# A change to a kernel

A Trainium2 kernel in raw Bass. Each change is traced through the code before it is run; then its result is given, and at the end why.

## The inputs

From the reference program:

~~~python
kernel_name = 'mk_cond_seq_d2_seqx_r4_830f2a'
~~~

The reference program's inputs, by name, type and shape:

~~~text
x: float32 [8, 512, 256]
cond_256: float32 [8, 64]
L0_cond_attn_gamma_w: float32 [256, 64]
L0_cond_attn_beta_w: float32 [256, 64]
L0_cond_W_q: float32 [256, 256]
L0_cond_W_k: float32 [256, 256]
L0_cond_W_v: float32 [256, 256]
L0_cond_W_o: float32 [256, 256]
L0_cond_attn_alpha_w: float32 [256, 64]
L0_cond_ffn_gamma_w: float32 [256, 64]
L0_cond_ffn_beta_w: float32 [256, 64]
L0_cond_gate_w: float32 [1024, 256]
L0_cond_hidden_w: float32 [1024, 256]
L0_cond_out_w: float32 [256, 1024]
L0_cond_out_b: float32 [256]
L0_cond_ffn_alpha_w: float32 [256, 64]
L1_cond_norm_w: float32 [256, 64]
L1_cond_up_w: float32 [2048, 256]
L1_cond_down_w: float32 [256, 1024]
~~~

## The kernel

This version passes the check below. Parts that the changes do not touch are left out, as marked.

~~~python
from contextlib import ExitStack
import concourse.bass as bass
from concourse import mybir
F32 = mybir.dt.float32
F32R = mybir.dt.float32r
F16 = mybir.dt.float16
BF16 = mybir.dt.bfloat16
ALU = mybir.AluOpType
ACT = mybir.ActivationFunctionType
AX_X = mybir.AxisListType.X
P = 128
EPS = 1e-6
QUANT_EPS = 1e-5
ROUND = 12582912.0
P_SHIFT = 6.931471805599453
def build(nc, x, cond, w, out):
    B, S, D = x.shape
    C = cond.shape[1]
    F = w["gate_w"].shape[0]
    H = 16
    DH = D // H
    SCALE = (H / D) ** 0.5
    KD = D // P
    KF = F // P
    TT = S // P
    HT = P // DH
    NPART = 3
    KROWS = 6 * DH
    VW = NPART * DH + 1
    Q_PARTS = (0, 1, 2, 0, 1, 0)
    K_PARTS = (0, 0, 0, 1, 1, 2)
    NCH = 2 * KF
    HALF = S // 2
    STEPS = 2 * H
    T_SQ1, T_XN1, T_XT1, T_H1, T_HH1, T_HL1 = 1, 2, 3, 4, 5, 5
    T_QK, T_V = (7, 8, 10, 11), (12, 13)
    T_MAX = 18
    GROUP = 4
    T_TURN = [T_MAX + 2 * GROUP * (g + 1) for g in range(H // GROUP)]
    T_ST = T_MAX + 11
    T_PV = T_ST + 3
    T_OT = T_PV + STEPS + 1
    T_OP = (T_OT + 3, T_OT + 4)
    T_SQ2, T_XN2, T_XT2, T_H2, T_HH2, T_HL2 = [T_OT + n for n in (6, 7, 8, 9, 10, 10)]
    T_GH = [T_OT + 13 + n - (n > 5) for n in range(NCH)]
    T_DOWN = [t + 2 for t in T_GH]
    T_BIAS = T_OT + 17
    assert T_DOWN[-1] + 1 < 3 * STEPS
    NP_BUF = 4
    ON_DVE = [6, 8, 10, 12, 14, 24]
    N_DVE = len(ON_DVE)
    N_POOL = STEPS - N_DVE
    KINDS = ("attn_gamma_w", "attn_beta_w", "ffn_gamma_w", "ffn_beta_w", "norm_w", "attn_alpha_w", "ffn_alpha_w")
    NSC = 5
    with ExitStack() as ctx:
        def sb(name, shape, dt=F32):
            return ctx.enter_context(nc.sbuf_tensor(name, shape, dt))
        def ps(name, shape, dt=F32):
            return ctx.enter_context(nc.psum_tensor(name, shape, dt))
        def sem(name):
            return ctx.enter_context(nc.semaphore(name))
        parts_d = nc.dram_tensor("parts_d", (B, 2, NPART, D, S), BF16).ap()
        v_d = nc.dram_tensor("v_d", (B, P, TT, H, VW), BF16).ap()
        shift_d = nc.dram_tensor("shift_d", (B, NPART, H * TT, P), BF16).ap()
        alpha_d = nc.dram_tensor("alpha_d", (B, 3 * D), F32).ap()
        x2_d = nc.dram_tensor("x2_d", (B, S, D), F32).ap()
# ... lines 67 to 72 left out
        ident_bf = sb("ident_bf", [P, P], BF16)
        ones = sb("ones", [P, P], F32)
# ... lines 75 to 84 left out
        wabs = sb("wabs", [P, 1])
        wmean = sb("wmean", [P, 1])
        winv = sb("winv", [P, 1])
# ... lines 88 to 102 left out
        kst = sb("kst", [P, H, S], BF16)
# ... lines 104 to 120 left out
        wdown = vst[:, :, :, :].rearrange("p t h w -> p (t h w)")[:, 0:KF * D].rearrange("p (k n) -> p k n", n=D)
# ... lines 122 to 127 left out
        stage_q = qst[:, :, :].rearrange("p h t -> p (h t)").bitcast(F32)
        stage_k = kst[:, :, :].rearrange("p h t -> p (h t)").bitcast(F32)
        raw_qkvo = stage_q[:, 0:4 * KD * D].rearrange("p (n i) -> p n i", i=D)
        raw_out = stage_q[:, 4 * KD * D:4 * KD * D + KD * F].rearrange("p (n i) -> p n i", i=F)
        raw_gh = stage_k.rearrange("p (n i) -> p n i", i=D)
        raw_up = stage_q.rearrange("p (n i) -> p n i", i=D)
        raw_down = stage_k[:, 0:KD * F]
        tern_t = stage_k[:, KD * F:2 * KD * F]
        tern = tern_t.bitcast(BF16)[:, 0:KD * F]
        core = ps("core", [P, 4, 512])
        smb = [core[:, n, :] for n in range(2)]
        stb = [core[:, 2 + n, :] for n in range(2)]
        core_flat = core[:, :, :].rearrange("p a b -> p (a b)")
        pvb = ps("pvb", [P, 512])
        gen = [ps(f"gen{i}", [P, 512]) for i in range(3)]
        xt_bank = gen[0][:, 0:KD * P]
        down_bank = gen[1][:, 0:D]
        qt_bank = pvb[:, :].bitcast(BF16)
        XT_BANK, QK_BANK, V_BANK, OT_BANK, OP_BANK = (2, 0), (0, 1, 1, 2), (0, 2), (0, 1), (1, 2)
        Y_BANK = 2
        wbank = gen + [pvb]
        names = """past raw_load raw_up_load raw_down_load cond_load ob_load ident_set consts_set cond_t cond_tc cw_t cw_tc
        tab_mm tab_copy row_mm row_copy row_ob alpha_stored kones
        wt_t wt_hi wt_lo cur_set cur2_set
        xa_load xr_load al_load sq1 ms1 rs1 xn1 xt1 h32_1 hh1 hl1
        qk_mm qk_h qk_r qk_m qk_l v_mm v_h v_r v_m v_l parts0_st parts1_st v_st stack0_ld stack1_ld v0_ld v1_ld
        smax_mm smax shift_t shift_c shift_st shift_ld
        st_mm exp_ ph_ pl_pool pl_dve pv_mm o_sum o_rec o_norm
        o_t oh ol oproj xt_ x1_ x1b sq2 ms2 rs2 xn2 xt2 h32_2 hh2 hl2
        gh_mm tanh_ u_ a_ ah a_lo y_mm yt x2_ x2_st
        wsum wsum_mm wq_ tern tern_t_ tern_c up_t up_hi up_lo
        x2_ld0 x2_ld1 x2_ld2 x2_ld3 xr_ld0 xr_ld1 xr_ld2 xr_ld3 out_st0 out_st1 out_st2 out_st3
        sq3 ms3 rs3 xn3 xt3 h32_3 hh3 hl3 g_mm v2_mm gelu hmul amax qscale q32_ qi_ q_t q_tc d_mm final
        """.split()
        s = {n: sem(n) for n in names}
        def need(eng, name, per, b, k):
            v = b * per + k
            if isinstance(v, int) and (v <= 0 or b >= B):
                return
            eng.wait_ge(s[name], v)
        def past(eng, b):
            if not isinstance(b, int):
                eng.sem_inc(s["past"], 1)
        def need_low(eng, b, m):
            n = sum(k <= m % STEPS for k in ON_DVE)
            if m % STEPS in ON_DVE:
                need(eng, "pl_dve", N_DVE, b + m // STEPS, n)
            else:
                need(eng, "pl_pool", N_POOL, b + m // STEPS, m % STEPS + 1 - n)
        def run_pipeline(eng, iteration):
            for i in (-1, 0, 1):
                iteration(i, i >= 1, i >= 0, True)
            with eng.Fori(2, B - 1) as i:
                iteration(i, True, True, True)
            for i in (B - 1, B):
                iteration(i, True, i < B, False)
        def timeline(i, prev, here, prep):
            there = (prep, here, prev)
            def at(z, t):
                return [i + 1 - t // STEPS] if t % STEPS == z and there[t // STEPS] else []
            def stream(z, t0):
                third = next(n for n in range(3) if t0 <= z + n * STEPS < t0 + STEPS)
                return [(i + 1 - third, z + third * STEPS - t0)] if there[third] else []
            return at, stream
        L_SQ3, L_XN3, L_XT3, L_H3, L_HH3 = -3, -2, -2, -1, -1
        L_Q, L_QT, L_DOWN = 0, 1, 2
        def tiles_at(i, prev, here, nxt):
            def at(z, lag):
                n = (z - lag) // TT
                return [(i + n, (z - lag) % TT)] if (here, nxt, prev)[n] else []
            return at
        def groups(raw, rows, kchunks, dst):
            tiles = [(r, k) for k in range(kchunks) for r in range(rows)]
            return [([raw(r, k) for r, k in tiles[4 * g:4 * g + 4]],
                     [t[:, :, :].rearrange("p k n -> p (k n)")[:, 512 * g:512 * g + 512] for t in dst])
                    for g in range(len(tiles) // 4)]
        def cols(raw):
            return lambda r, k: raw[:, r, k * P:(k + 1) * P]
        WG = (groups(cols(raw_qkvo), 3 * KD, KD, wqkv)
              + groups(cols(raw_qkvo[:, 3 * KD:4 * KD, :]), KD, KD, wo)
              + groups(cols(raw_gh), 2 * KF, KD, wgh)
              + groups(cols(raw_out), KD, KF, wout))
        WG_UP = groups(cols(raw_up), 2 * KF, KD, wup)
        block = ctx.enter_context(nc.Block())
        def rows_of(t, b):
            return t[bass.ds(b, 1), :, :].rearrange("o (t p) d -> p (o t) d", p=P)
        @block.sync
        def _(sp):
            def need_sp(name, per, b, k):
                need(sp, name, per, b, k)
                past(sp, b)
            sp.dma_start(condr[:, :], cond).then_inc(s["cond_load"], 16)
            for i, n in enumerate(KINDS):
                sp.dma_start(cw[:, i, :, :], w[n].rearrange("(k p) c -> p k c", p=P)).then_inc(s["cond_load"], 16)
            sp.dma_start(obrow[:, :], w["out_b"].rearrange("(o d) -> o d", o=1).broadcast_to([B, D])).then_inc(s["ob_load"], 16)
            for i, n in enumerate(("W_q", "W_k", "W_v", "W_o")):
                sp.dma_start(raw_qkvo[:, KD * i:KD * i + KD, :], w[n].rearrange("(r p) i -> p r i", p=P)).then_inc(s["raw_load"], 16)
            for i, n in enumerate(("gate_w", "hidden_w")):
                sp.dma_start(raw_gh[:, KF * i:KF * i + KF, :], w[n].rearrange("(r p) i -> p r i", p=P)).then_inc(s["raw_load"], 16)
            sp.dma_start(raw_out, w["out_w"].rearrange("(r p) i -> p r i", p=P)).then_inc(s["raw_load"], 16)
            sp.wait_ge(s["row_ob"], 1)
            sp.dma_start(alpha_d, arow[:, :]).then_inc(s["alpha_stored"], 16)
            sp.wait_ge(s["alpha_stored"], 16)
            def stack(b, tile):
                for n in range(2):
                    need_sp(f"parts{n}_st", 16 * KD, b, 16 * (tile + 1))
                need_sp("st_mm", 2 * STEPS, b - 1, HT * 4 * (tile + 1))
                for st, which, parts in ((qst, 0, Q_PARTS), (kst, 1, K_PARTS)):
                    for g, part in enumerate(parts):
                        sp.dma_start(st[g * DH:(g + 1) * DH, tile * HT:(tile + 1) * HT, :],
# ... lines 238 to 252 left out
            def store_parts(b, j):
                need_sp("qk_l", 2 * KD, b, j + 1)
                sp.dma_start(parts_d[bass.ds(b, 1), j % 2, :, (j // 2) * P:(j // 2 + 1) * P, :].rearrange("o n p t -> p (o n) t"),
                             qk3[:, j % 2, :, :]).then_inc(s[f"parts{j % 2}_st"], 16)
            def store_x2(b):
                need_sp("x2_", 2, b, 2)
                sp.dma_start(rows_of(x2_d, b), x1[:, :, :]).then_inc(s["x2_st"], 16)
            def iteration(i, prev, here, prep):
                last, nxt = i - 1, i + 1
                if not here and prev:
                    sp.wait_ge(s["st_mm"], 2 * STEPS * B)
                    sp.dma_start(raw_down.rearrange("p (r i) -> p r i", i=F), w["down_w"].rearrange("(r p) i -> p r i", p=P)).then_inc(s["raw_down_load"], 16)
                    sp.dma_start(raw_up, w["up_w"].rearrange("(r p) i -> p r i", p=P)).then_inc(s["raw_up_load"], 16)
                if prep:
                    need_sp("sq1", TT, nxt, 0)
                    need_sp("xn1", TT, nxt, 0)
                    sp.dma_start(xa[:, :, :], rows_of(x, nxt)).then_inc(s["xa_load"], 16)
                if not isinstance(i, int) or i >= 2:
                    store_x2(i - 2)
                if prev:
                    need_sp("x1_", 2, last, 0)
                    sp.dma_start(xr[:, :, :], rows_of(x, last)).then_inc(s["xr_load"], 16)
                    need_sp("yt", 2, last, 0)
                    need_sp("x1b", 1, last, 0)
                    sp.dma_start(al[:, :], alpha_d[bass.ds(last, 1), :].broadcast_to([P, 3 * D])).then_inc(s["al_load"], 16)
                if here:
                    v_load(i, 1)
                    shift(i, 1)
                if prep:
                    store_parts(nxt, 0)
                    store_parts(nxt, 1)
                if here:
                    shift(i, 2)
                if prep:
                    store_parts(nxt, 2)
                    store_parts(nxt, 3)
                    if isinstance(i, int) and i == -1:
                        sp.wait_ge(s["wt_hi"], len(WG))
                        sp.wait_ge(s["wt_lo"], len(WG))
                    stack(nxt, 0)
                    need_sp("v_l", TT // 2, nxt, TT // 2)
                    sp.dma_start(v_d[bass.ds(nxt, 1), :, :, :, :].rearrange("o p t h w -> p (o t h w)"), v3[:, :, :, :]).then_inc(s["v_st"], 16)
                    v_load(nxt, 0)
                if here:
                    shift(i, 3)
                if prep:
                    shift(nxt, 0)
                    stack(nxt, 1)
                if prev and not here:
                    store_x2(last)
            run_pipeline(sp, iteration)
            sp.wait_ge(s["x2_st"], 16 * B)
            def tile_of(t, b, n):
                return t[bass.ds(b, 1), n * P:(n + 1) * P, :].rearrange("o p d -> p (o d)")
# ... lines 307 to 321 left out
        @block.gpsimd
        def _(pool):
            pool.memset(ident[:, :], 0.0).then_inc(s["ident_set"], 1)
            pool.memset(ident_bf[:, :], 0.0).then_inc(s["ident_set"], 1)
            pool.wait_ge(s["ident_set"], 2)
            for m in (ident, ident_bf):
                pool.affine_select(out=m[:, :], in_=m[:, :], compare_op=ALU.not_equal, fill=1.0, base=0,
                                   pattern=[[-1, P]], channel_multiplier=1).then_inc(s["ident_set"], 1)
            pool.memset(ones[:, :], 1.0).then_inc(s["consts_set"], 1)
            pool.memset(half_pow[:, :], -0.5).then_inc(s["consts_set"], 1)
            pool.memset(v3[:, :, :, VW - 1:VW], 1.0).then_inc(s["consts_set"], 1)
            pool.wait_ge(s["consts_set"], 3)
            pool.wait_ge(s["wt_lo"], len(WG))
            pool.memset(kst[KROWS:KROWS + NPART, :, :], 1.0).then_inc(s["kones"], 1)
            pool.wait_ge(s["kones"], 1)
            def rstd(b, i):
                need(pool, f"sq{i}", TT, b, TT)
                past(pool, b)
                st = stat[:, i % 2]
                pool.tensor_scalar(st[:, 1, :], st[:, 0, :], 1.0 / D, EPS, ALU.mult, ALU.add).then_inc(s[f"ms{i}"], 1)
                need(pool, f"ms{i}", 1, b, 1)
                pool.tensor_tensor(st[:, 2, :], st[:, 1, :], half_pow[:, :], ALU.pow).then_inc(s[f"rs{i}"], 1)
            def h_lo(b, i, h):
                for k in range(KD):
                    need(pool, f"hh{i}", KD, b, k + 1)
                    pool.tensor_tensor(h[1][:, k, :], h32[:, k, :], h[0][:, k, :].bitcast(F32), ALU.subtract).then_inc(s[f"hl{i}"], 1)
            def low(b, m):
                need(pool, "ph_", STEPS, b, m + 1)
                need(pool, "pv_mm", STEPS, b, m + 1 - NP_BUF)
                pool.tensor_tensor(pl[:, m % NP_BUF, :], p32[:, m % NP_BUF, :], ph[:, m % NP_BUF, :], ALU.subtract).then_inc(s["pl_pool"], 1)
            def qk_parts(b, j):
                need(pool, "qk_m", 2 * KD, b, j + 1)
                pool.tensor_tensor(qk3[:, j % 2, 2, :], rest[j], qk3[:, j % 2, 1, :], ALU.subtract).then_inc(s["qk_l"], 1)
            def v_parts(b, j):
                need(pool, "v_m", TT // 2, b, j + 1)
                res = rest[2 + j].rearrange("p (t h d) -> p t h d", t=2, h=H)
                pool.tensor_tensor(v3[:, 2 * j:2 * j + 2, :, 2 * DH:3 * DH], res, v3[:, 2 * j:2 * j + 2, :, DH:2 * DH], ALU.subtract).then_inc(s["v_l"], 1)
            def bias(b):
                need(pool, "xn2", TT, b, TT)
                need(pool, "al_load", 16, b, 16)
                pool.tensor_tensor(x1[:, :, :], x1[:, :, :], al[:, 2 * D:3 * D].unsqueeze(1).broadcast_to([P, TT, D]), ALU.add).then_inc(s["x1b"], 1)
            def a_low(b, n):
                need(pool, "ah", NCH, b, n + 1)
                need(pool, "y_mm", NCH, b, n - 1)
                pool.tensor_tensor(a2[1][:, n % 2, :], a32[:, n % 2, :], a2[0][:, n % 2, :].bitcast(F32), ALU.subtract).then_inc(s["a_lo"], 1)
            def iteration(i, *there):
                at, stream = timeline(i, *there)
                for z in range(STEPS):
                    for b in at(z, T_SQ1):
                        rstd(b, 1)
                    for b in at(z, T_SQ2):
                        rstd(b, 2)
                    for n, t in enumerate(T_GH):
                        for b in at(z, t + 2):
                            a_low(b, n)
                    for b in at(z, T_HL1):
                        h_lo(b, 1, hp)
                    for b in at(z, T_HL2):
                        h_lo(b, 2, hs)
                    for j, t in enumerate(T_QK):
                        for b in at(z, t + 2):
                            qk_parts(b, j)
                    for j, t in enumerate(T_V):
                        for b in at(z, t + 2):
                            v_parts(b, j)
                    for b, m in stream(z, T_ST + 1):
                        if m not in ON_DVE:
                            low(b, m)
                    for b in at(z, T_BIAS):
                        bias(b)
            run_pipeline(pool, iteration)
            def rstd_b(b, t):
                need(pool, "sq3", TT, b, t + 1)
                past(pool, b)
                pool.tensor_scalar(stat[:, 0, 1, t:t + 1], stat[:, 0, 0, t:t + 1], 1.0 / D, EPS, ALU.mult, ALU.add).then_inc(s["ms3"], 1)
                need(pool, "ms3", TT, b, t + 1)
                pool.tensor_tensor(stat[:, 0, 2, t:t + 1], stat[:, 0, 1, t:t + 1], half_pow[:, 0:1], ALU.pow).then_inc(s["rs3"], 1)
            def h_lo_b(b, t):
                need(pool, "hh3", TT, b, t + 1)
                a = slice(t * P, (t + 1) * P)
                pool.tensor_tensor(hs[1][:, :, a], h32[:, :, a], hs[0][:, :, a].bitcast(F32), ALU.subtract).then_inc(s["hl3"], 1)
            def integers(b, t):
                need(pool, "q32_", TT, b, t + 1)
                need(pool, "q_t", TT, b, t - 1)
                past(pool, b)
                pool.tensor_scalar(qi[t % 2], q32[t % 2], -ROUND, 1.0, ALU.add, ALU.mult).then_inc(s["qi_"], 1)
            def iteration_b(i, *there):
                at = tiles_at(i, *there)
# ... lines 410 to 418 left out
        def _(act):
            def split_hi(gs, t_sem, hi_sem, lo_sem):
                for g, (_, dst) in enumerate(gs):
                    act.wait_ge(s[t_sem], g + 1)
                    act.copy(dst[0], wbank[g % 4][:, :]).then_inc(s[hi_sem], 1)
            split_hi(WG, "wt_t", "wt_hi", "wt_lo")
            def squares(b, i, src):
                for t in range(TT):
                    act.activation(xn[:, t, :], src[:, t, :], ACT.Square, accum_out=stat[:, i % 2, 0, t:t + 1]).then_inc(s[f"sq{i}"], 1)
            def h_hi(b, i, h):
                for k in range(KD):
                    need(act, f"h32_{i}", KD, b, k + 1)
                    act.copy(h[0][:, k, :], h32[:, k, :]).then_inc(s[f"hh{i}"], 1)
# ... lines 432 to 437 left out
            def high(b, m):
                need(act, "exp_", 2 * STEPS, b, 2 * m + 2)
                need(act, "pv_mm", STEPS, b, m + 1 - NP_BUF)
                act.copy(ph[:, m % NP_BUF, :], p32[:, m % NP_BUF, :]).then_inc(s["ph_"], 1)
# ... lines 442 to 447 left out
            def a_high(b, n):
                need(act, "a_", NCH, b, n + 1)
                need(act, "y_mm", NCH, b, n - 1)
                act.copy(a2[0][:, n % 2, :], a32[:, n % 2, :]).then_inc(s["ah"], 1)
            def qk_high(b, j):
                need(act, "qk_mm", 2 * KD, b, j + 1)
                need(act, f"parts{j % 2}_st", 16 * KD, b, 16 * (j // 2))
                act.copy(qk3[:, j % 2, 0, :], gen[QK_BANK[j]][:, :]).then_inc(s["qk_h"], 1)
            def v_high(b, j):
                need(act, "v_mm", TT // 2, b, j + 1)
                need(act, "v_st", 16, b, 0)
                act.copy(v3[:, 2 * j:2 * j + 2, :, 0:DH], gen[V_BANK[j]][:, :].rearrange("p (t h d) -> p t h d", t=2, h=H)).then_inc(s["v_h"], 1)
            def qk_middle(b, j):
                need(act, "qk_r", 2 * KD, b, j + 1)
                act.copy(qk3[:, j % 2, 1, :], rest[j]).then_inc(s["qk_m"], 1)
            def v_middle(b, j):
                need(act, "v_r", TT // 2, b, j + 1)
                act.copy(v3[:, 2 * j:2 * j + 2, :, DH:2 * DH], rest[2 + j].rearrange("p (t h d) -> p t h d", t=2, h=H)).then_inc(s["v_m"], 1)
            def o_high(b):
                need(act, "gh_mm", NCH, b, 0)
                for k in range(KD):
                    need(act, "o_t", KD, b, k + 1)
                    act.copy(hs[0][:, k, :], gen[OT_BANK[k]][:, :]).then_inc(s["oh"], 1)
            def iteration(i, *there):
                at, stream = timeline(i, *there)
                for z in range(STEPS):
                    for j, t in enumerate(T_QK):
                        for b in at(z, t + 1):
                            qk_high(b, j)
                    for j, t in enumerate(T_V):
                        for b in at(z, t + 1):
                            v_high(b, j)
                    for b in at(z, T_OT + 1):
                        o_high(b)
                    for n, t in enumerate(T_GH):
                        for b in at(z, t + 1):
                            tanh(b, n)
                        for b in at(z, t + 2):
                            a_high(b, n)
                    for b, m in stream(z, T_ST):
                        exp(b, m)
                    for j, t in enumerate(T_QK):
                        for b in at(z, t + 2):
                            qk_middle(b, j)
                    for j, t in enumerate(T_V):
                        for b in at(z, t + 2):
                            v_middle(b, j)
                    for b in at(z, T_SQ1):
                        need(act, "xa_load", 16, b, 16)
                        need(act, "v_l", TT // 2, b, 0)
                        need(act, "xt2", KD, b - 3, KD)
                        squares(b, 1, xa)
                    for b in at(z, T_HH1):
                        need(act, "v_mm", TT // 2, b, 0)
                        h_hi(b, 1, hp)
                    for b in at(z, T_SQ2):
                        need(act, "x1_", 2, b, 2)
                        need(act, "xt1", KD, b + 2, KD)
                        squares(b, 2, x1)
                    for b in at(z, T_HH2):
                        h_hi(b, 2, hs)
                    for b, m in stream(z, T_ST + 1):
                        high(b, m)
# ... lines 511 to 531 left out
        def _(dve):
            dve.wait_ge(s["cond_t"], 1)
            dve.tensor_copy(condT[:, :], gen[0][0:C, 0:B]).then_inc(s["cond_tc"], 1)
            dve.wait_ge(s["cw_t"], 1)
            n_cwT = len(KINDS) * D
            dve.tensor_copy(p32_flat[0:C, n_cw:n_cw + n_cwT], core_flat[0:C, 0:n_cwT]).then_inc(s["cw_tc"], 1)
            dve.wait_ge(s["tab_mm"], 1)
            nt = NSC * KD
            dve.tensor_copy(table[:, 0:nt - KD, :].rearrange("p n b -> p (n b)"), gen[1][:, 0:(nt - KD) * B]).then_inc(s["tab_copy"], 1)
            dve.tensor_scalar(table[:, nt - KD:nt, :].rearrange("p n b -> p (n b)"), gen[1][:, (nt - KD) * B:nt * B], 1.0, None, ALU.add).then_inc(s["tab_copy"], 1)
            dve.wait_ge(s["row_mm"], 1)
            dve.tensor_copy(arow[:, 0:2 * D], pvb[0:B, :]).then_inc(s["row_copy"], 1)
            dve.wait_ge(s["row_copy"], 1)
            dve.wait_ge(s["ob_load"], 16)
            dve.tensor_tensor(arow[:, 2 * D:3 * D], arow[:, D:2 * D], obrow[:, :], ALU.mult).then_inc(s["row_ob"], 1)
            def split_lo(gs, hi_sem, lo_sem):
                for g, (_, dst) in enumerate(gs):
                    dve.wait_ge(s[hi_sem], g + 1)
                    dve.tensor_tensor(dst[1], wbank[g % 4][:, :], dst[0].bitcast(F32), ALU.subtract).then_inc(s[lo_sem], 1)
            split_lo(WG, "wt_hi", "wt_lo")
            dve.wait_ge(s["tab_copy"], 2)
            def xnorm(b, i, src):
                need(dve, f"rs{i}", 1, b, 1)
                for t in range(TT):
                    dve.tensor_scalar(xn[:, t, :], src[:, t, :], stat[:, i % 2, 2, t:t + 1], None, ALU.mult).then_inc(s[f"xn{i}"], 1)
            def affine(b, i, gamma, beta, c):
                for k in range(KD):
                    need(dve, f"xt{i}", KD, b, k + 1)
                    scale = cur[:, c, gamma * KD + k:gamma * KD + k + 1]
                    if beta is None:
                        dve.tensor_scalar(h32[:, k, :], gen[XT_BANK[k]][:, :], scale, None, ALU.mult).then_inc(s[f"h32_{i}"], 1)
                    else:
                        dve.tensor_scalar(h32[:, k, :], gen[XT_BANK[k]][:, :], scale, cur[:, c, beta * KD + k:beta * KD + k + 1],
                                          ALU.mult, ALU.add).then_inc(s[f"h32_{i}"], 1)
            def tiles(t):
                return t.rearrange("p (t d) -> p t d", t=2)
            def scaled(name, to, src, col):
                dve.tensor_tensor(tiles(to), tiles(src[:, :]),
                                  al[:, col:col + D].unsqueeze(1).broadcast_to([P, 2, D]), ALU.mult).then_inc(s[name], 1)
            def maxima(b, n):
                need(dve, "smax_mm", 2 * STEPS, b, n + 1)
                dve.tensor_reduce(negmax[:, n // TT, n % TT:n % TT + 1], smb[n % 2], AX_X, ALU.max, negate=True).then_inc(s["smax"], 1)
            def shift_parts(b, g):
                ng = H // GROUP
                need(dve, "shift_t", ng, b, g + 1)
                dve.tensor_scalar(shift32[:, 0, :], smb[0][0:GROUP * TT, 0:P], P_SHIFT / SCALE, None, ALU.add).then_inc(s["shift_c"], 1)
                need(dve, "shift_st", 16 * ng, b, 16 * g)
                need(dve, "shift_c", 5 * ng, b, 5 * g + 1)
                dve.tensor_copy(shift3[:, 0, :], shift32[:, 0, :]).then_inc(s["shift_c"], 1)
                need(dve, "shift_c", 5 * ng, b, 5 * g + 2)
                dve.tensor_tensor(shift32[:, 1, :], shift32[:, 0, :], shift3[:, 0, :], ALU.subtract).then_inc(s["shift_c"], 1)
                need(dve, "shift_c", 5 * ng, b, 5 * g + 3)
                dve.tensor_copy(shift3[:, 1, :], shift32[:, 1, :]).then_inc(s["shift_c"], 1)
                need(dve, "shift_c", 5 * ng, b, 5 * g + 4)
                dve.tensor_tensor(shift3[:, 2, :], shift32[:, 1, :], shift3[:, 1, :], ALU.subtract).then_inc(s["shift_c"], 1)
            def low(b, m):
                need(dve, "ph_", STEPS, b, m + 1)
                need(dve, "pv_mm", STEPS, b, m + 1 - NP_BUF)
                dve.tensor_tensor(pl[:, m % NP_BUF, :], p32[:, m % NP_BUF, :], ph[:, m % NP_BUF, :], ALU.subtract).then_inc(s["pl_dve"], 1)
            def heads_out(b, r):
                need(dve, "pv_mm", STEPS, b, 4 * r + 4)
                need(dve, "o_norm", H, b, 2 * r)
                pv = pvb[:, 0:2 * TT * VW].rearrange("p (q w) -> p q w", w=VW)
                dve.tensor_reduce(osum[:, :, :], pv[:, :, 0:NPART * DH].rearrange("p q (n d) -> p q d n", n=NPART),
                                  AX_X, ALU.add).then_inc(s["o_sum"], 1)
                dve.reciprocal(orec[:, :].unsqueeze(2), pv[:, :, VW - 1:VW]).then_inc(s["o_rec"], 1)
                need(dve, "o_sum", H // 2, b, r + 1)
                need(dve, "o_rec", H // 2, b, r + 1)
                if r == 0:
                    need(dve, "o_t", KD, b, 0)
                for k in range(2):
                    h = 2 * r + k
                    dve.tensor_tensor(o[:, :, h * DH:(h + 1) * DH], osum[:, k * TT:(k + 1) * TT, :],
                                      orec[:, k * TT:(k + 1) * TT].unsqueeze(2).broadcast_to([P, TT, DH]), ALU.mult).then_inc(s["o_norm"], 1)
            def qk_rest(b, j):
                need(dve, "qk_h", 2 * KD, b, j + 1)
                dve.tensor_tensor(rest[j], gen[QK_BANK[j]][:, :], qk3[:, j % 2, 0, :], ALU.subtract).then_inc(s["qk_r"], 1)
            def v_rest(b, j):
                need(dve, "v_h", TT // 2, b, j + 1)
                need(dve, "qk_l", 2 * KD, b, 3 + j)
                dve.tensor_tensor(rest[2 + j].rearrange("p (t h d) -> p t h d", t=2, h=H),
                                  gen[V_BANK[j]][:, :].rearrange("p (t h d) -> p t h d", t=2, h=H),
                                  v3[:, 2 * j:2 * j + 2, :, 0:DH], ALU.subtract).then_inc(s["v_r"], 1)
            def o_low(b):
                for k in range(KD):
                    need(dve, "oh", KD, b, k + 1)
                    dve.tensor_tensor(hs[1][:, k, :], gen[OT_BANK[k]][:, :], hs[0][:, k, :].bitcast(F32), ALU.subtract).then_inc(s["ol"], 1)
            def first_residual(b, c):
                if c == 0:
# ... lines 621 to 626 left out
                need(dve, "xt_", 2, b, c + 1)
                dve.tensor_tensor(x1[:, 2 * c:2 * c + 2, :], tiles(xt[c]), xr[:, 2 * c:2 * c + 2, :], ALU.add).then_inc(s["x1_"], 1)
            def swiglu(b, n):
                need(dve, "tanh_", NCH, b, n + 1)
                dve.scalar_tensor_tensor(out=ug[:, n % 2, :], in0=th[:, n % 2, :], scalar=1.0,
                                         in1=gen[n % 2][:, 0:HALF], op0=ALU.add, op1=ALU.mult).then_inc(s["u_"], 1)
                need(dve, "u_", NCH, b, n + 1)
                need(dve, "a_lo", NCH, b, n - 1)
                dve.scalar_tensor_tensor(out=a32[:, n % 2, :], in0=ug[:, n % 2, :], scalar=0.5,
                                         in1=gen[n % 2][:, HALF:2 * HALF], op0=ALU.mult, op1=ALU.mult).then_inc(s["a_"], 1)
            def second_residual(b, c):
                if c == 0:
                    need(dve, "x1b", 1, b, 1)
                need(dve, "y_mm", NCH, b, KF * (c + 1))
                scaled("yt", h32[:, c, :], gen[Y_BANK], D)
                need(dve, "yt", 2, b, c + 1)
                dve.tensor_tensor(x1[:, 2 * c:2 * c + 2, :], tiles(h32[:, c, :]), x1[:, 2 * c:2 * c + 2, :], ALU.add).then_inc(s["x2_"], 1)
            def iteration(i, *there):
                at, stream = timeline(i, *there)
                for z in range(STEPS):
                    for c in range(2):
                        for b in at(z, T_DOWN[KF * (c + 1) - 1] + 1):
                            second_residual(b, c)
                    for b, m in stream(z, T_PV + 1):
                        if m % 4 == 3:
                            heads_out(b, m // 4)
                    for g, t in enumerate(T_TURN):
                        for b in at(z, t):
                            shift_parts(b, g)
                    for b, m in stream(z, T_MAX):
                        maxima(b, 2 * m)
                    for n, t in enumerate(T_GH):
                        for b in at(z, t + 1):
                            swiglu(b, n)
                    for b, m in stream(z, T_MAX):
                        maxima(b, 2 * m + 1)
                    for b in at(z, T_XN1):
                        dve.tensor_copy(cur[:, 0, :].unsqueeze(2), table[:, :, bass.ds(b, 1)]).then_inc(s["cur_set"], 1)
                        xnorm(b, 1, xa)
                    for b in at(z, T_H1):
                        need(dve, "cur_set", 1, b, 1)
                        affine(b, 1, 0, 1, 0)
                    for c in range(2):
                        for b in at(z, T_OP[c] + 1):
                            first_residual(b, c)
                    for b in at(z, T_XN2):
                        dve.tensor_copy(cur[:, 1, :].unsqueeze(2), table[:, :, bass.ds(b, 1)]).then_inc(s["cur2_set"], 1)
                        xnorm(b, 2, x1)
                    for b in at(z, T_H2):
                        need(dve, "cur2_set", 1, b, 1)
                        need(dve, "hl1", KD, b + 2, KD)
                        affine(b, 2, 2, 3, 1)
                    for b, m in stream(z, T_ST + 1):
                        if m in ON_DVE:
                            low(b, m)
                    for b in at(z, T_OT + 1):
                        o_low(b)
                    for j, t in enumerate(T_QK):
                        for b in at(z, t + 1):
                            qk_rest(b, j)
                    for j, t in enumerate(T_V):
                        for b in at(z, t + 1):
                            v_rest(b, j)
            run_pipeline(dve, iteration)
            dve.wait_ge(s["raw_down_load"], 16)
            dve.tensor_reduce(wabs[:, :], raw_down, AX_X, ALU.add, apply_absolute_value=True).then_inc(s["wsum"], 1)
            dve.wait_ge(s["wsum_mm"], 1)
            dve.tensor_scalar(wmean[:, :], gen[0][:, 0:1], 1.0 / (D * F), QUANT_EPS, ALU.mult, ALU.max).then_inc(s["wq_"], 1)
            dve.wait_ge(s["wq_"], 1)
            dve.reciprocal(winv[:, :], wmean[:, :]).then_inc(s["wq_"], 1)
            dve.wait_ge(s["wq_"], 2)
            dve.tensor_scalar(tern_t, raw_down, winv[:, 0:1], 1.0, ALU.mult, ALU.min).then_inc(s["wq_"], 1)
            dve.wait_ge(s["wq_"], 3)
            dve.tensor_scalar(raw_down, tern_t, -1.0, ROUND, ALU.max, ALU.add).then_inc(s["wq_"], 1)
            dve.wait_ge(s["wq_"], 4)
            dve.tensor_scalar(tern, raw_down, ROUND, None, ALU.subtract).then_inc(s["tern"], 1)
            dve.wait_ge(s["tern_t_"], 1)
            dve.tensor_copy(wdown[:, :, :].rearrange("p k n -> p (k n)"), core_flat[:, 0:KD * P * KF // 2].bitcast(BF16)).then_inc(s["tern_c"], 1)
            split_lo(WG_UP, "up_hi", "up_lo")
            def norm_b(b, t):
                if t == 0:
                    need(dve, "h32_3", KD * TT, b, 0)
                    dve.tensor_copy(cur[:, 0, :].unsqueeze(2), table[:, :, bass.ds(b, 1)]).then_inc(s["cur_set"], 1)
                need(dve, "rs3", TT, b, t + 1)
                dve.tensor_scalar(xn[:, t, :], xa[:, t, :], stat[:, 0, 2, t:t + 1], None, ALU.mult).then_inc(s["xn3"], 1)
            def scale_b(b, t):
                need(dve, "xt3", TT, b, t + 1)
                if t == 0:
                    need(dve, "cur_set", 1, b, B + 1)
                for k in range(KD):
                    dve.tensor_scalar(h32[:, k, t * P:(t + 1) * P], xt_bank[:, k * P:(k + 1) * P], cur[:, 0, 4 * KD + k:4 * KD + k + 1],
                                      None, ALU.mult).then_inc(s["h32_3"], 1)
            def h_mul(b, t, c):
                need(dve, "gelu", 2 * TT, b, 2 * t + c + 1)
                need(dve, "v2_mm", 2 * TT, b, 2 * t + c + 1)
                dve.tensor_tensor(hb[t % 2][:, c * S:(c + 1) * S], stb[c], ge[:, c, 0:S], ALU.mult).then_inc(s["hmul"], 1)
            def quantise(b, t):
                need(dve, "hmul", 2 * TT, b, 2 * t + 2)
                q = [qs[:, t, n:n + 1] for n in range(4)]
                dve.tensor_reduce(q[0], hb[t % 2], AX_X, ALU.max, apply_absolute_value=True).then_inc(s["amax"], 1)
                need(dve, "amax", TT, b, t + 1)
                dve.tensor_scalar(q[1], q[0], QUANT_EPS, 1.0 / 127.0, ALU.max, ALU.mult).then_inc(s["qscale"], 1)
                need(dve, "qscale", 3 * TT, b, 3 * t + 1)
                dve.reciprocal(q[2], q[1]).then_inc(s["qscale"], 1)
                dve.tensor_scalar(q[3], q[1], wmean[:, 0:1], None, ALU.mult).then_inc(s["qscale"], 1)
                need(dve, "qscale", 3 * TT, b, 3 * t + 3)
                need(dve, "qi_", TT, b, t - 1)
                dve.tensor_scalar(q32[t % 2], hb[t % 2], q[2], ROUND, ALU.mult, ALU.add).then_inc(s["q32_"], 1)
            def q_copy(b, t):
                need(dve, "q_t", TT, b, t + 1)
                need(dve, "d_mm", TT, b, t - 1)
                dve.tensor_scalar(qT[t % 2], qt_bank, 127.0, -128.0, ALU.min, ALU.max).then_inc(s["q_tc"], 1)
            def finish(b, t):
                need(dve, "d_mm", TT, b, t + 1)
                need(dve, f"xr_ld{t}", 16, b, 16)
                need(dve, f"out_st{t}", 16, b, 0)
                dve.scalar_tensor_tensor(out=x1[:, t, :], in0=down_bank, scalar=qs[:, t, 3:4],
                                         in1=xr[:, t, :], op0=ALU.mult, op1=ALU.add).then_inc(s["final"], 1)
            def iteration_b(i, *there):
                at = tiles_at(i, *there)
# ... lines 747 to 763 left out
        def _(pe):
            def exact(out_, terms, start=True, stop=True, **kw):
                passes = [(l[a], r[c]) for l, r in terms for a, c in ((0, 0), (0, 1), (1, 0))]
                for i, (l, r) in enumerate(passes):
                    last = pe.matmul(out_, l, r, start=start and i == 0, stop=stop and i == len(passes) - 1, **kw)
                return last
            pe.wait_ge(s["ident_set"], 4)
            pe.wait_ge(s["cond_load"], 16 * (1 + len(KINDS)))
            pe.transpose(gen[0][0:C, 0:B], condr[:, :], ident[0:B, 0:B]).then_inc(s["cond_t"], 1)
            for i in range(len(KINDS)):
                for k in range(KD):
                    last = pe.transpose(core_flat[0:C, (i * KD + k) * P:(i * KD + k + 1) * P], cw[:, i, k, :], ident[:, :])
            last.then_inc(s["cw_t"], 1)
            pe.wait_ge(s["cond_tc"], 1)
            pe.wait_ge(s["cw_tc"], 1)
            for i in range(NSC):
                for k in range(KD):
                    n = i * KD + k
                    last = pe.matmul(gen[1][:, n * B:(n + 1) * B], cwT[:, i, k * P:(k + 1) * P], condT[:, :], start=True, stop=True)
            last.then_inc(s["tab_mm"], 1)
            pe.matmul(pvb[0:B, :], condT[:, :], cwT[:, NSC:NSC + 2, :].rearrange("c n d -> c (n d)"), start=True, stop=True).then_inc(s["row_mm"], 1)
            pe.wait_ge(s["tab_copy"], 2)
            pe.wait_ge(s["row_copy"], 1)
            def transpose_weights(gs, t_sem, lo_sem):
                for g, (src, _) in enumerate(gs):
                    if g >= 4:
                        pe.wait_ge(s[lo_sem], g - 3)
                    for i, a in enumerate(src):
                        last = pe.transpose(wbank[g % 4][:, i * P:(i + 1) * P], a, ident[:, :])
                    last.then_inc(s[t_sem], 1)
            pe.wait_ge(s["raw_load"], 16 * 7)
            transpose_weights(WG, "wt_t", "wt_lo")
            pe.wait_ge(s["wt_lo"], len(WG))
            pe.wait_ge(s["consts_set"], 3)
            def norm_t(b, i):
                need(pe, f"xn{i}", TT, b, TT)
                for k in range(KD):
                    for t in range(TT):
                        last = pe.transpose(gen[XT_BANK[k]][:, t * P:(t + 1) * P], xn[:, t, k * P:(k + 1) * P], ident[:, :])
                    last.then_inc(s[f"xt{i}"], 1)
            def col(pair, k, a, n):
                return [t[:, k, a:a + n] for t in pair]
            def scores_max(b, n):
# ... lines 807 to 810 left out
                h, q = n // TT, n % TT
                pe.matmul(smb[n % 2], qst[0:KROWS, h, q * P:(q + 1) * P], kst[0:KROWS, h, :], start=True, stop=True).then_inc(s["smax_mm"], 1)
            def shift_turn(b, g):
                need(pe, "smax", 2 * STEPS, b, TT * GROUP * (g + 1))
                pe.transpose(smb[0][0:GROUP * TT, 0:P], negmax[:, g * GROUP:(g + 1) * GROUP, :].rearrange("p h t -> p (h t)"), ident[:, :]).then_inc(s["shift_t"], 1)
# ... lines 816 to 883 left out
            def swiglu_down(b, n):
                c, j = n // KF, n % KF
                if n == 0:
                    need(pe, "v_r", TT // 2, b + 2, 2)
                if n == KF:
                    need(pe, "yt", 2, b, 1)
                need(pe, "ah", NCH, b, n + 1)
                need(pe, "a_lo", NCH, b, n + 1)
                for t in range(2):
                    last = exact(gen[Y_BANK][:, t * D:(t + 1) * D],
                                 [([p[:, n % 2, t * P:(t + 1) * P] for p in a2], [p[:, j, :] for p in wout])],
                                 start=(j == 0 and t == 0), stop=(j == KF - 1), skip_group_check=True)
                last.then_inc(s["y_mm"], 1)
            def iteration(i, *there):
                at, stream = timeline(i, *there)
                for z in range(STEPS):
                    turned = [(b, g) for g, t in enumerate(T_TURN) for b in at(z, t)]
                    for b, g in turned:
                        shift_turn(b, g)
                    if not turned:
                        for b, m in stream(z, T_MAX):
                            scores_max(b, 2 * m)
                    for b, m in stream(z, T_ST):
                        if isinstance(b, int) and b == 0 and m == 0:
                            pe.wait_ge(s["kones"], 1)
                        scores(b, m)
                    for b, m in stream(z, T_PV):
                        weighted(b, m)
                    for b, g in turned:
                        need(pe, "shift_c", 5 * (H // GROUP), b, 5 * g + 1)
                        for b2, m in stream(z, T_MAX):
                            scores_max(b2, 2 * m)
                    for b, m in stream(z, T_MAX):
                        scores_max(b, 2 * m + 1)
                    for b in at(z, T_OT):
                        turn_o(b)
                    for b in at(z, T_XT1):
                        need(pe, "v_r", TT // 2, b, 0)
                        need(pe, "yt", 2, b - 3, 2)
                        need(pe, "ol", KD, b - 2, 1)
                        norm_t(b, 1)
                    for c in range(2):
                        for b in at(z, T_OP[c]):
                            project_o(b, c)
                    for j, t in enumerate(T_QK):
                        for b in at(z, t):
                            project_qk(b, j)
                    for b in at(z, T_XT2):
                        need(pe, "qk_r", 2 * KD, b + 2, 1)
                        norm_t(b, 2)
                    for j, t in enumerate(T_V):
                        for b in at(z, t):
                            project_v(b, j)
                    for n, t in enumerate(T_GH):
                        for b in at(z, t):
                            gate_hidden(b, n)
                    for n, t in enumerate(T_DOWN):
                        for b in at(z, t):
                            swiglu_down(b, n)
            run_pipeline(pe, iteration)
            pe.wait_ge(s["x2_"], 2 * B)
            pe.wait_ge(s["wsum"], 1)
            pe.matmul(gen[0][:, 0:1], ones[:, :], wabs[:, :], start=True, stop=True).then_inc(s["wsum_mm"], 1)
            pe.wait_ge(s["tern"], 1)
            down_t = core_flat[:, 0:KD * P * KF // 2].bitcast(BF16)
            for j in range(KF):
                for r in range(KD):
                    last = pe.transpose(down_t[:, (j * KD + r) * P:(j * KD + r + 1) * P], tern[:, r * F + j * P:r * F + (j + 1) * P], ident_bf[:, :])
            last.then_inc(s["tern_t_"], 1)
            pe.wait_ge(s["raw_up_load"], 16)
            transpose_weights(WG_UP, "up_t", "up_lo")
            pe.wait_ge(s["up_lo"], len(WG_UP))
            pe.wait_ge(s["tern_c"], 1)
            def norm_t_b(b, t):
                need(pe, "xn3", TT, b, t + 1)
                need(pe, "h32_3", KD * TT, b, KD * t)
                for k in range(KD):
                    last = pe.transpose(xt_bank[:, k * P:(k + 1) * P], xn[:, t, k * P:(k + 1) * P], ident[:, :])
                last.then_inc(s["xt3"], 1)
            def unit(b, t, c):
                if c == 0:
# ... lines 965 to 997 left out
_INS = ["x", "cond_256"] + ["L0_cond_" + n for n in _L0] + ["L1_cond_" + n for n in _L1]
def kernel(**inputs):
# ... lines 1000 to 1004 left out
    for name in _INS:
        a = _np.ascontiguousarray(inputs[name])
        arrays[f"in_{name}_dram"] = a
        aps[name] = nc.dram_tensor(f"in_{name}_dram", a.shape, mybir.dt.from_np(a.dtype), kind="ExternalInput").ap()
    out = nc.dram_tensor("out_dram", arrays["in_x_dram"].shape, F32, kind="ExternalOutput").ap()
# ... lines 1010 to 1014 left out
~~~

## The check

Each version is built for the chip and then run in the instruction-level simulator with its race detector on. The run must end, and the outputs must be finite and agree with the reference within bounds. A version can fail by a data race, a semaphore race, a deadlock, NaN or inf, wrong values, a read of memory that it has not written, or a refusal by the build. The simulator fills memory that was never written with NaN and refuses most reads of bytes that still belong to an earlier tile.

## Change 1, to the kernel above

~~~diff
--- before.py
+++ after.py
@@ -45,6 +45,7 @@
     T_GH = [T_OT + 13 + n - (n > 5) for n in range(NCH)]
     T_DOWN = [t + 2 for t in T_GH]
     T_BIAS = T_OT + 17
+    Z_TERN = 4
     assert T_DOWN[-1] + 1 < 3 * STEPS
     NP_BUF = 4
     ON_DVE = [6, 8, 10, 12, 14, 24]
@@ -146,7 +147,7 @@
         XT_BANK, QK_BANK, V_BANK, OT_BANK, OP_BANK = (2, 0), (0, 1, 1, 2), (0, 2), (0, 1), (1, 2)
         Y_BANK = 2
         wbank = gen + [pvb]
-        names = """past raw_load raw_up_load raw_down_load cond_load ob_load ident_set consts_set cond_t cond_tc cw_t cw_tc
+        names = """past raw_load raw_up_load raw_down_load raw_qkvo_load cond_load ob_load ident_set consts_set cond_t cond_tc cw_t cw_tc
         tab_mm tab_copy row_mm row_copy row_ob alpha_stored kones
         wt_t wt_hi wt_lo cur_set cur2_set
         xa_load xr_load al_load sq1 ms1 rs1 xn1 xt1 h32_1 hh1 hl1
@@ -221,7 +222,7 @@
                 sp.dma_start(cw[:, i, :, :], w[n].rearrange("(k p) c -> p k c", p=P)).then_inc(s["cond_load"], 16)
             sp.dma_start(obrow[:, :], w["out_b"].rearrange("(o d) -> o d", o=1).broadcast_to([B, D])).then_inc(s["ob_load"], 16)
             for i, n in enumerate(("W_q", "W_k", "W_v", "W_o")):
-                sp.dma_start(raw_qkvo[:, KD * i:KD * i + KD, :], w[n].rearrange("(r p) i -> p r i", p=P)).then_inc(s["raw_load"], 16)
+                sp.dma_start(raw_qkvo[:, KD * i:KD * i + KD, :], w[n].rearrange("(r p) i -> p r i", p=P)).then_inc(s["raw_qkvo_load"], 16)
             for i, n in enumerate(("gate_w", "hidden_w")):
                 sp.dma_start(raw_gh[:, KF * i:KF * i + KF, :], w[n].rearrange("(r p) i -> p r i", p=P)).then_inc(s["raw_load"], 16)
             sp.dma_start(raw_out, w["out_w"].rearrange("(r p) i -> p r i", p=P)).then_inc(s["raw_load"], 16)
@@ -331,9 +332,6 @@
             pool.memset(half_pow[:, :], -0.5).then_inc(s["consts_set"], 1)
             pool.memset(v3[:, :, :, VW - 1:VW], 1.0).then_inc(s["consts_set"], 1)
             pool.wait_ge(s["consts_set"], 3)
-            pool.wait_ge(s["wt_lo"], len(WG))
-            pool.memset(kst[KROWS:KROWS + NPART, :, :], 1.0).then_inc(s["kones"], 1)
-            pool.wait_ge(s["kones"], 1)
             def rstd(b, i):
                 need(pool, f"sq{i}", TT, b, TT)
                 past(pool, b)
@@ -387,6 +385,11 @@
                     for b, m in stream(z, T_ST + 1):
                         if m not in ON_DVE:
                             low(b, m)
+                    if isinstance(i, int) and i == -1 and z == T_V[1] + 3:
+                        pool.wait_ge(s["wt_lo"], len(WG))
+                        pool.wait_ge(s["v_l"], TT // 2)
+                        pool.memset(kst[KROWS:KROWS + NPART, :, :], 1.0).then_inc(s["kones"], 1)
+                        pool.wait_ge(s["kones"], 1)
                     for b in at(z, T_BIAS):
                         bias(b)
             run_pipeline(pool, iteration)
@@ -641,6 +644,21 @@
                 scaled("yt", h32[:, c, :], gen[Y_BANK], D)
                 need(dve, "yt", 2, b, c + 1)
                 dve.tensor_tensor(x1[:, 2 * c:2 * c + 2, :], tiles(h32[:, c, :]), x1[:, 2 * c:2 * c + 2, :], ALU.add).then_inc(s["x2_"], 1)
+            def ternary_weights():
+                dve.wait_ge(s["raw_down_load"], 16)
+                dve.tensor_reduce(wabs[:, :], raw_down, AX_X, ALU.add, apply_absolute_value=True).then_inc(s["wsum"], 1)
+                dve.wait_ge(s["wsum_mm"], 1)
+                dve.tensor_scalar(wmean[:, :], pvb[:, 0:1], 1.0 / (D * F), QUANT_EPS, ALU.mult, ALU.max).then_inc(s["wq_"], 1)
+                dve.wait_ge(s["wq_"], 1)
+                dve.reciprocal(winv[:, :], wmean[:, :]).then_inc(s["wq_"], 1)
+                dve.wait_ge(s["wq_"], 2)
+                dve.tensor_scalar(tern_t, raw_down, winv[:, 0:1], 1.0, ALU.mult, ALU.min).then_inc(s["wq_"], 1)
+                dve.wait_ge(s["wq_"], 3)
+                dve.tensor_scalar(raw_down, tern_t, -1.0, ROUND, ALU.max, ALU.add).then_inc(s["wq_"], 1)
+                dve.wait_ge(s["wq_"], 4)
+                dve.tensor_scalar(tern, raw_down, ROUND, None, ALU.subtract).then_inc(s["tern"], 1)
+                dve.wait_ge(s["tern_t_"], 1)
+                dve.tensor_copy(wdown[:, :, :].rearrange("p k n -> p (k n)"), core_flat[:, 0:KD * P * KF // 2].bitcast(BF16)).then_inc(s["tern_c"], 1)
             def iteration(i, *there):
                 at, stream = timeline(i, *there)
                 for z in range(STEPS):
@@ -653,6 +671,8 @@
                     for g, t in enumerate(T_TURN):
                         for b in at(z, t):
                             shift_parts(b, g)
+                    if isinstance(i, int) and i == B and z == Z_TERN:
+                        ternary_weights()
                     for b, m in stream(z, T_MAX):
                         maxima(b, 2 * m)
                     for n, t in enumerate(T_GH):
@@ -688,20 +708,6 @@
                         for b in at(z, t + 1):
                             v_rest(b, j)
             run_pipeline(dve, iteration)
-            dve.wait_ge(s["raw_down_load"], 16)
-            dve.tensor_reduce(wabs[:, :], raw_down, AX_X, ALU.add, apply_absolute_value=True).then_inc(s["wsum"], 1)
-            dve.wait_ge(s["wsum_mm"], 1)
-            dve.tensor_scalar(wmean[:, :], gen[0][:, 0:1], 1.0 / (D * F), QUANT_EPS, ALU.mult, ALU.max).then_inc(s["wq_"], 1)
-            dve.wait_ge(s["wq_"], 1)
-            dve.reciprocal(winv[:, :], wmean[:, :]).then_inc(s["wq_"], 1)
-            dve.wait_ge(s["wq_"], 2)
-            dve.tensor_scalar(tern_t, raw_down, winv[:, 0:1], 1.0, ALU.mult, ALU.min).then_inc(s["wq_"], 1)
-            dve.wait_ge(s["wq_"], 3)
-            dve.tensor_scalar(raw_down, tern_t, -1.0, ROUND, ALU.max, ALU.add).then_inc(s["wq_"], 1)
-            dve.wait_ge(s["wq_"], 4)
-            dve.tensor_scalar(tern, raw_down, ROUND, None, ALU.subtract).then_inc(s["tern"], 1)
-            dve.wait_ge(s["tern_t_"], 1)
-            dve.tensor_copy(wdown[:, :, :].rearrange("p k n -> p (k n)"), core_flat[:, 0:KD * P * KF // 2].bitcast(BF16)).then_inc(s["tern_c"], 1)
             split_lo(WG_UP, "up_hi", "up_lo")
             def norm_b(b, t):
                 if t == 0:
@@ -786,12 +792,14 @@
             pe.wait_ge(s["row_copy"], 1)
             def transpose_weights(gs, t_sem, lo_sem):
                 for g, (src, _) in enumerate(gs):
+                    if gs is WG and g == 4 * KD * KD // 4:
+                        pe.wait_ge(s["raw_load"], 16 * 3)
                     if g >= 4:
                         pe.wait_ge(s[lo_sem], g - 3)
                     for i, a in enumerate(src):
                         last = pe.transpose(wbank[g % 4][:, i * P:(i + 1) * P], a, ident[:, :])
                     last.then_inc(s[t_sem], 1)
-            pe.wait_ge(s["raw_load"], 16 * 7)
+            pe.wait_ge(s["raw_qkvo_load"], 16 * 4)
             transpose_weights(WG, "wt_t", "wt_lo")
             pe.wait_ge(s["wt_lo"], len(WG))
             pe.wait_ge(s["consts_set"], 3)
@@ -894,9 +902,20 @@
                                  [([p[:, n % 2, t * P:(t + 1) * P] for p in a2], [p[:, j, :] for p in wout])],
                                  start=(j == 0 and t == 0), stop=(j == KF - 1), skip_group_check=True)
                 last.then_inc(s["y_mm"], 1)
+            def ternary_weights():
+                pe.wait_ge(s["wsum"], 1)
+                pe.matmul(pvb[:, 0:1], ones[:, :], wabs[:, :], start=True, stop=True).then_inc(s["wsum_mm"], 1)
+                pe.wait_ge(s["tern"], 1)
+                down_t = core_flat[:, 0:KD * P * KF // 2].bitcast(BF16)
+                for j in range(KF):
+                    for r in range(KD):
+                        last = pe.transpose(down_t[:, (j * KD + r) * P:(j * KD + r + 1) * P], tern[:, r * F + j * P:r * F + (j + 1) * P], ident_bf[:, :])
+                last.then_inc(s["tern_t_"], 1)
             def iteration(i, *there):
                 at, stream = timeline(i, *there)
                 for z in range(STEPS):
+                    if isinstance(i, int) and i == B and z == Z_TERN:
+                        ternary_weights()
                     turned = [(b, g) for g, t in enumerate(T_TURN) for b in at(z, t)]
                     for b, g in turned:
                         shift_turn(b, g)
@@ -941,15 +960,6 @@
                         for b in at(z, t):
                             swiglu_down(b, n)
             run_pipeline(pe, iteration)
-            pe.wait_ge(s["x2_"], 2 * B)
-            pe.wait_ge(s["wsum"], 1)
-            pe.matmul(gen[0][:, 0:1], ones[:, :], wabs[:, :], start=True, stop=True).then_inc(s["wsum_mm"], 1)
-            pe.wait_ge(s["tern"], 1)
-            down_t = core_flat[:, 0:KD * P * KF // 2].bitcast(BF16)
-            for j in range(KF):
-                for r in range(KD):
-                    last = pe.transpose(down_t[:, (j * KD + r) * P:(j * KD + r + 1) * P], tern[:, r * F + j * P:r * F + (j + 1) * P], ident_bf[:, :])
-            last.then_inc(s["tern_t_"], 1)
             pe.wait_ge(s["raw_up_load"], 16)
             transpose_weights(WG_UP, "up_t", "up_lo")
             pe.wait_ge(s["up_lo"], len(WG_UP))
~~~

### Trace

1. The hunks in order.
 - `Z_TERN = 4` is new.
 - Semaphore `raw_qkvo_load` is new.
 - SP: the four W_q..W_o loads into `raw_qkvo` count on it; the other three loads stay on `raw_load`.
 - Pool: the memset of `kst[KROWS:KROWS + NPART]`, with its `wt_lo` and `kones` waits, moves from before the pipeline into i = -1 at z = `T_V[1] + 3`, with a new `v_l` wait.
 - DVE: the ternary block becomes a function called at i = B, z = 4. It reads `pvb[:, 0:1]` instead of `gen[0][:, 0:1]`, and its old place after `run_pipeline` is removed.
 - PE: the first weight wait is `raw_qkvo_load` 64; a `raw_load` 48 wait is added at group `4 * KD * KD // 4`.
 - PE: the ternary matmul and transposes become a function at i = B, z = 4, with output in `pvb`. The old block is removed, and `pe.wait_ge(s["x2_"], 2 * B)` goes with it.

2. Shapes. `pvb[0:B, :]` is copied to `arow[:, 0:2 * D]`, so D = 256, KD = 2, DH = 16, KROWS = 96. `smb` rows of 512 give S = 512 and TT = 4. `raw_up` holds 4096/256 = 16 row tiles = 2·KF, so KF = 8, F = 1024, NCH = 16. Times: T_ST = 29, T_PV = 32, T_OT = 65, T_OP = 68 and 69, T_GH = 78..92, T_DOWN = 80..94, T_V = 12 and 13.

3. Load split. Does PE transpose data not yet landed? WG has 3 qkv groups (12 tiles/4), 1 wo group, then gate/hidden from g = 4. `4 * KD * KD // 4` is 4. Groups 0..3 read only `raw_qkvo`, covered by the full count 64 of four DMAs. From g = 4, `raw_load` ≥ 48 is the full count of its three DMAs. By the Trainium skill on DMA completion, only the full count means landed, and both waits are for full counts. For `WG_UP`, `gs is WG` is false, so no stray wait. Closed.

4. The kones memset. At i = -1, z = 16, Pool has issued `v_parts` at z = 14 and 15, so `v_l` reaches 2. `wt_lo` reaches `len(WG)` before DVE enters its pipeline, so staging reads of `raw_gh` in `kst` are over. SP's `stack(0, 0)` writes `kst` rows g·DH for 6 parts, rows 0..95; the memset covers 96..98. The first consumer is `scores(0, 0)` at z = 29 of i = -1, behind `pe.wait_ge(s["kones"], 1)`. Pool work before z = 16 depends on QK and V stages, not on scores, so no cycle appears. Could dropping Pool's early `wt_lo` wait expose `rstd`? It waits `sq1`, which ACT issues after `split_hi(WG)`; its operands are columns of `stat` and, in the second op, `half_pow`. The printed lines show no staging read of them. Closed on what is printed.

5. Which work is live at i = B? There = (prep, here, prev) = (False, False, True), so only t = 64..95 with b = B-1. The stream at T_PV + 1 = 33 gives m = 31 at z = 0: `heads_out(B-1, 7)`. `turn_o` is at z = 1, `o_high`/`o_low` at z = 2, `project_o` at z = 4 and 5. Scores, maxima and shift turns for B-1 ended in i = B-1.

6. Deadlock at z = 4? SP at the start of i = B waits `st_mm` for 2·STEPS·B, which PE produced in i = B-1, then loads `raw_down` and `raw_up`. DVE reaches z = 4 after `o_low`, fed by ACT at z = 2 from `turn_o` at z = 1, all before PE's own z = 4. Then the exchange is wsum (DVE) → wsum_mm (PE) → tern (DVE) → tern_t_ (PE) → tern_c (DVE). Each side's next step waits only for the step just before it. `turn_o` is partly left out, but its place in PE order is unchanged. No cycle is found.

7. Is `pvb` free at the moved matmul? Its last readers are the two DVE ops of `heads_out(B-1, 7)`, and DVE then waits `o_sum` and `o_rec` at r + 1 = 8 before going on. `wsum` comes later on DVE, and PE waits for `wsum`. DVE reads `pvb[:, 0:1]` after `wsum_mm`; PE and DVE agree on the new bank. Closed by `need(dve, "o_rec", H // 2, b, r + 1)`.

8. Are the other targets free? `down_t` covers 1024 fp32 columns of `core_flat`, exactly `smb[0]` and `smb[1]`. PE already waited `smax` = 64 at the last turn (g = 3), and `shift_c` 5·3 + 1 = 16 covers the last read of `smb[0]`. `wdown` overwrites `vst`; `heads_out` waited `pv_mm` = 32, so every weighted matmul is done. `tern` fills the second half of `kst`, whose readers finished by `st_mm`. `ones` was set before `consts_set` 3, which PE has waited. Closed.

9. Now the removed `pe.wait_ge(s["x2_"], 2 * B)`. After `run_pipeline`, PE runs `pe.wait_ge(s["raw_up_load"], 16)` and `transpose_weights(WG_UP, ...)`, which writes `wbank[g % 4]` with `wbank = gen + [pvb]`. A `lo_sem` wait exists only for g ≥ 4. Groups 0..3 therefore rely on earlier ordering for gen[0], gen[1], gen[2] and pvb.
 - gen[0] and gen[1]: last readers are tanh (ACT) and `swiglu` for n = 14 and 15 (DVE). PE's `swiglu_down(B-1, 15)` waits `ah` and `a_lo` at 16, downstream of `a_`, so those reads are done.
 - pvb: read last by the `wmean` op, incrementing `wq_`; `tern` follows it and PE waited `tern`. Done.
 - gen[2]: `Y_BANK = 2`. This needs its own step.

10. gen[2] at the end. `swiglu_down(B-1, 15)` at z = 94 - 64 = 30 increments `y_mm` to 16 for that batch. DVE at z = 31 runs `second_residual(B-1, 1)`: `need(dve, "y_mm", NCH, b, KF * (c + 1))`, then `scaled("yt", h32[:, c, :], gen[Y_BANK], D)`, reading all 512 columns of gen[2]. Does PE wait for that read? Its last `yt` wait inside the batch is `need(pe, "yt", 2, b, 1)` at n = KF = 8, which covers c = 0. The `norm_t` wait `need(pe, "yt", 2, b - 3, 2)` belongs to T_XT1, not live at i = B. `raw_up_load` came from SP at the start of i = B and depends on nothing from DVE's end. `tern`, waited at z = 4, precedes this read. So group g = 2 writes gen[2] with nothing ordering it after the c = 1 read.

11. Could timing hide it? PE has eight transposes (groups 0 and 1) between `y_mm` and group 2, while DVE must see `y_mm` and then read 512 fp32 columns from PSUM. They may overlap or not, but no semaphore path joins read to write. The Trainium skill says PE writing and VectorE reading one bank at once is a PSUM collision, and that engines are ordered only by semaphores. `x2_` = 2·B was the closing edge: it follows `yt` through `need(dve, "yt", 2, b, c + 1)`. The later waits `up_lo` and `tern_c` come after the write or predate the read.

12. Weighing. The load split, the kones move and the early ternary block close on printed lines. The unordered pair is PE's `WG_UP` group 2 transpose into gen[2] against DVE's `yt` read for batch B-1, c = 1. It is present on every schedule, and the race detector sees it before any output is compared. Forecast: the check stops on a data race on that PSUM bank.

Verdict before the run: it fails with a data race (chance of passing: 4 in 100).

### Result

The version failed with a data race.

~~~text
PsumBankConflict: PSUM bank conflict (core 0): DVE READ(gen2) and the earlier PE WRITE(gen2) both use PSUM bank 7, partitions 0-31, and nothing orders them: the earlier instruction is PE instruction #8343 and engine DVE is only synchronized with PE instructions through #8331.
Prior Instruction I-12316 :  PE Matmult out=[dt.float32@gen2_set+384:[[512, 128], [1, 128]]] in=[dt.float32@ident_set:[[128, 128], [1, 128]], dt.float32@qst_set+2816:[[4096, 128], [1, 128]]] start_tensor_calc=True stop_tensor_calc=True is_transpose=True tile_size=(128, 128) tile_position=(0, 0)  update:S[up_t]++1
Current Instruction I-5950 : DVE TensorTensor wait:S[y_mm]>=128 out=[dt.float32@h32_set+512:[[1024, 128], [1, 512]]] in=[dt.float32@gen2_set:[[512, 128], [1, 512]], dt.float32@al_set+256:[[768, 128], [0, 2], [1, 256]]] op=AluOpType.mult  update:S[yt]++1
~~~

## Trying a fix

Steps 9 and 10 found it: PE #8343 is the fourth transpose of `WG_UP` group 2, into gen2 at +384; DVE's `yt` read waits only `y_mm` 128. The repair restores `x2_` at `2 * B` before the bank's reuse, leaving the early ternary block in place.

~~~diff
--- before.py
+++ after.py
@@ -961,4 +961,5 @@
                             swiglu_down(b, n)
             run_pipeline(pe, iteration)
+            pe.wait_ge(s["x2_"], 2 * B)
             pe.wait_ge(s["raw_up_load"], 16)
             transpose_weights(WG_UP, "up_t", "up_lo")
~~~

The last `x2_` increment follows the c = 1 `yt` read of gen[2], so every `WG_UP` transpose now follows that read. DVE needs only `y_mm` from PE there, already issued, so the wait adds no cycle. The count is two per batch. A second fault in left-out aliases of the early Pool or ternary work remains possible, but the printed lines support a pass. Chance of passing: 90 in 100.

The patched version passed the check.

The run confirms that the restored `x2_` wait orders the bank's reuse, and it shows no second fault; the patched version was not run on a chip. The patch cures the fault. It gives up the overlap of `WG_UP` groups 0 and 1, which use other banks, with the last residual. A `yt` wait at `2 * B` just before group 2 would order this pair more narrowly. No hunk was tested alone.

## Why change 1 failed

The rule is in the Trainium skill: different engines need a semaphore between accesses to the same PSUM bank × quadrant, and a collision raises an error and can give wrong data. Before the change, the `x2_` wait ahead of the ternary matmul also protected this bank's reuse. A chip could also overwrite the sums before DVE reads them; whether the accesses overlap there was not run.

The trace in hindsight. The forecast was right, by the right cause. Step 10 decided it, and step 9 correctly singled out `gen[2]` among the four banks.

Step 8 is false where it says "`tern` fills the second half of `kst`": `tern_t` fills that half, while `tern` is `[:, 0:KD * F]` in bf16, the first 4 KiB of its 8 KiB. The closing argument still holds, since the readers finish first. In step 1, "with output in `pvb`" is true of the ternary matmul only: the transposes write `down_t`, which lies in `core_flat`, as step 8 has it.

The patched version's pass settles, for the simulator, the doubts over the load split, the late `kst` memset and the early ternary block taken together. Steps 4, 6 and 8 leaned partly on left-out lines such as `turn_o` and `scores`.

To carry over. When a block moves earlier and its leading wait is deleted with it, check what the code that stays behind writes first. Here the `x2_` wait also guarded the reuse of `gen[2]` by the next `wbank` transposes.
